# A change to a kernel

A Trainium2 kernel in raw Bass. Each change is traced through the code before it is run; then its result is given, and at the end why.

## The inputs

From the reference program:

~~~python
kernel_name = 'mk_recurrent_d1_jaxref_r4_3ddf59'
~~~

The reference program's inputs, by name, type and shape:

~~~text
L0_attn_hidden_states: float32 [4, 1024, 256]
L0_attn_attn_norm_w: float32 [256]
L0_attn_Wq: float32 [256, 1024]
L0_attn_Wk: float32 [256, 1024]
L0_attn_Wv: float32 [256, 1024]
L0_attn_Wo: float32 [1024, 256]
L0_attn_attn_out_norm_w: float32 [128]
L0_attn_mlp_norm_w: float32 [256]
L0_attn_Wgate: float32 [256, 1024]
L0_attn_Wup: float32 [256, 1024]
L0_attn_Wdown: float32 [1024, 256]
L0_ffn_w_gate: float32 [704, 256]
L0_ffn_w_up: float32 [704, 256]
L0_ffn_w_down: float32 [256, 704]
~~~

## The kernel

This version passes the check below. Parts that the changes do not touch are left out, as marked.

~~~python
from contextlib import ExitStack
import concourse.bass as bass
from concourse import mybir
ALU = mybir.AluOpType
ACT = mybir.ActivationFunctionType
AX_X = mybir.AxisListType.X
F32 = mybir.dt.float32
F32R = mybir.dt.float32r
U32 = mybir.dt.uint32
I32 = mybir.dt.int32
P = 128
BANK = 512
QUAD = 32
QUADS = P // QUAD
# ... lines 15 to 42 left out
def build(nc, x, attn_w, Wq, Wk, Wv, Wo, out_w, mlp_w, Wgate, Wup, Wdown, w_gate, w_up, w_down, out):
    batches, tokens, D = x.shape
    HD = Wq.shape[1]
    H = HD // P
# ... lines 47 to 54 left out
    CH = BANK // P
    TB = CH * P
    HALVES = tokens // TB
    BLOCKS = batches * HALVES
    STEPS = HALVES * H
# ... lines 60 to 62 left out
    WCOLS = KD * HD
    assert batches == 4 and T4 % 2 == 0
    PIECE = INTER // batches
# ... lines 66 to 69 left out
    moved = nc.dram_tensor("moved", (QUADS, P, 2 * CH * QUAD), F32).ap()
    kept_xq, kept_h2 = (nc.dram_tensor(name, (BLOCKS, QUADS, P, KD * CH * QUAD), F32).ap()
                        for name in ("kept_xq", "kept_h2"))
    kept_h4 = nc.dram_tensor("kept_h4", (2, QUADS, P, T4 * QUAD), F32).ap()
# ... lines 74 to 77 left out
    with ctx:
        def sb(name, shape, dt):
            return ctx.enter_context(nc.sbuf_tensor(name, shape, dt))
        def sem(name):
            return ctx.enter_context(nc.semaphore(name))
# ... lines 83 to 142 left out
        small = one.cut(12, CH)
# ... lines 144 to 153 left out
        raw_out = work[:, out_at:out_at + WCOLS].rearrange("p (h n) -> p h n", h=H)
        leaving = one.cut(QUADS, 2, CH * QUAD)
        arriving = r_gate4[:, 0:2 * TB].bitcast(F32).rearrange("p (a i x) -> p a i x", a=QUADS, i=2)
        gu_piece = h_flat[:, 0:2 * PIECE].rearrange("p (i n) -> p i n", i=2)
        def by_quads(tile, k):
            return tile.rearrange("p (c k a t) -> p k c a t", c=CH, k=KD, a=QUADS)[:, k]
        def turned(tile, k):
            return tile.rearrange("p (a k c t) -> p k c a t", a=QUADS, k=KD, c=CH)[:, k]
        def landed(tile, k):
            return tile.rearrange("p (b k c t) -> p k c b t", b=QUADS, k=KD, c=CH)[:, k]
        def turned4_sb(tile):
            return tile.rearrange("p a (f t) -> p f a t", t=QUAD)
        def as_tokens(row):
            return row.rearrange("p (c b t) -> p c b t", c=CH, b=QUADS)
        def in_quads(tile):
            return tile.rearrange("p (a x) -> p a x", a=QUADS)
        k_perm, o_perm = (leaving[:, :, i, :].rearrange("p a (c e) -> p c a e", c=CH) for i in range(2))
        k_landed, o_landed = (arriving[:, :, i, :].rearrange("p a (c e) -> p c a e", c=CH) for i in range(2))
        o_plain = leaving[:, :, 1, :]
        assert CH == QUADS
# ... lines 174 to 191 left out
        hq_in_last = xq_in[:, 0:QUADS * T4 * QUAD].rearrange("p (a x) -> p a x", a=QUADS)
        hqT_last = r_k[:, 0:2 * T4 * P].rearrange("p (a f n) -> p a f n", a=2, f=T4)
        two.at = x2_end
        h4_turned_sb = two.cut(QUADS, T4 * QUAD)
        s_gate = two.cut(TB)
        hq_in = work[:, down4_at:down4_at + QUADS * T4 * QUAD].rearrange("p (a x) -> p a x", a=QUADS)
# ... lines 198 to 204 left out
        ps = ctx.enter_context(nc.psum_tensor("ps", [P, 8, BANK], F32))
        s_const = sem("s_const")
        def split_product(pe, out_ap, weight, activation, kinds, first, last, skip=False):
            for n, (wp, ap) in enumerate(PRODUCTS):
# ... lines 209 to 211 left out
                done = pe.matmul(out_ap, a, b, start=first and n == 0, stop=last and n == 2,
                                 skip_group_check=skip)
            return done
        B_Q, B_K, B_V, B_SCORE, B_STATE, B_O, B_Y = 0, 1, 2, 3, 4, 5, 6
        B_TURN = B_V
        H_BANKS, FIRST_H_BANKS = (B_K, B_SCORE), (B_STATE, B_SCORE)
        LAG, ROLL = 2, 3
        PLAIN = STEPS - LAG - 1
        WARM = 4
        DVE_CENTRES = 1
        FIRST_V_BANKS = (B_O, B_STATE, B_TURN, B_Y)
# ... lines 223 to 225 left out
        W_OUT = 6
        projections = ((Wq, wq), (Wk, wk), (Wv, wv))
        w_loaded = [sem(f"weight_part{i}_loaded") for i in range(len(w_parts) + 1)]
# ... lines 229 to 232 left out
        h2_ready, h2_turned, h2_stored = sem("h2_ready"), sem("h2_turned"), sem("h2_stored")
        x_loaded, xn_ready = sem("x_loaded"), sem("xn_ready")
        first_x = [sem(f"first_x_chunk{c}_loaded") for c in range(CH)]
        centred_by_dve, centred_by_act, diagonal = sem("first_x_centred_by_dve"), sem("first_x_centred_by_act"), sem("factor_diagonal")
        minus_mean = sem("minus_mean_ready")
        ln_arg_ready, ln_root_ready = sem("ln_arg_ready"), sem("ln_root_ready")
        h_ready, h_turned = sem("h_ready"), sem("h_turned")
        hT_hi, hT_ready = sem("hT_hi"), sem("hT_ready")
        q_done, q_ready = sem("q_done"), sem("q_ready")
        k_done, k_ready = sem("k_done"), sem("k_ready")
        v_done, v_ready = sem("v_done"), sem("v_ready")
        k_perm_ready, k_tok_ready = sem("k_perm_ready"), sem("k_tok_ready")
        leaving_clear, moved_out, moved_in = sem("leaving_clear"), sem("moved_out"), sem("moved_in")
        oT_ready, k_turned = sem("oT_ready"), sem("k_turned")
        scores_done, attn_ready = sem("scores_done"), sem("attn_ready")
        ds_done, state_ready = sem("ds_done"), sem("state_ready")
# ... lines 249 to 254 stand in the diff
        attn_cleared = sem("attn_cleared")
        dve1 = sem("dve1_done")
        def updates(j):
            return CH if j < H else CH - 1
        def updates_before(j):
            return sum(updates(i) for i in range(j))
        UPDATES = updates_before(STEPS)
        LNA, LNR, LNY, LNU = 0, 1, 2, 3
        OA, OR, OS, RO = 2, 3, 4, 5
        XA, XR, XS = 6, 7, 8
# ... lines 265 to 270 stand in the diff
        wdown_loaded, wdown_hi, wdown_ready = sem("wdown_loaded"), sem("wdown_hi"), sem("wdown_ready")
        w4_loaded, down4_loaded = sem("w_gate4_loaded"), sem("w_down4_loaded")
        w4_hi, w4_ready = sem("w4_hi"), sem("w4_ready")
        xq_loaded, h2_loaded, xb_loaded = sem("xq_loaded"), sem("h2_loaded"), sem("xb_loaded")
        xT_hi, xT_ready = sem("xT_hi"), sem("xT_ready")
        gate_done, up_done, s_gate_ready = sem("gate_done"), sem("up_done"), sem("silu_gate_ready")
        hm_ready, hm_hi, hmT_ready = sem("hm_ready"), sem("hm_hi"), sem("hmT_ready")
        gate4_done, up4_done, s_gate4_ready = sem("gate4_done"), sem("up4_done"), sem("silu_gate4_ready")
        h4_ready, h4_quantized = sem("h4_ready"), sem("h4_quantized")
        h4_turned, hq_hi, hqT_ready = sem("h4_turned"), sem("hq_hi"), sem("hqT_ready")
        hq_stored, hq_loaded = sem("hq_stored"), sem("hq_loaded")
        out4_done, g4_ready = sem("out4_done"), sem("g4_ready")
        mlp_done, sum_read = sem("mlp_done"), sem("sum_read")
        product_ready, res_ready, out_stored = sem("product_ready"), sem("res_ready"), sem("out_stored")
        dve2 = sem("dve2_done")
        TURNS = 2 * KD
# ... lines 287 to 292 left out
        def piece_transfers(m):
            return QUADS if m < 4 else QUADS * T4 // 2
# ... lines 295 to 305 left out
        with nc.Block() as block:
            @block.sync
            def _(sp):
                for c in range(CH):
                    sp.dma_start(x_in[:, c, :], x_blocks[0][:, c, :]).then_inc(first_x[c], 16)
                def load_weight(i):
                    n, c0, c1 = w_parts[i]
                    w = projections[n][0].rearrange("(k p) n -> p k n", p=P)
                    sp.dma_start(raw_w[n][:, :, c0:c1], w[:, :, c0:c1]).then_inc(w_loaded[i], 16)
                for i in range(W_OUT):
                    load_weight(i)
                def exchange(value, o=None, turned_o=None, again=True):
                    if not again:
                        sp.wait_ge(leaving_clear, 1)
                        sp.wait_ge(k_perm_ready, 1)
                    else:
                        sp.wait_ge(moved_in, 16 * QUADS * (value - 1))
# ... lines 323 to 328 stand in the diff
                        sp.wait_ge(k_tok_ready, value - 1)
                    if turned_o is not None:
                        sp.wait_ge(oT_ready, turned_o)
                    sp.wait_ge(moved_out, 16 * value)
                    for q in range(QUADS):
                        sp.dma_start(arriving[q * QUAD:(q + 1) * QUAD].rearrange("p a i x -> p a (i x)"),
                                     moved[q].rearrange("(a p) x -> p a x", a=QUADS)).then_inc(moved_in, 16)
                def attention_transfers(b, j, first, final):
                    t0, n0 = b * STEPS, b * HALVES
                    h, s = j % H, j // H
                    n = n0 + s
# ... lines 340 to 345 stand in the diff
                            sp.wait_ge(xq_stored, 16 * n)
                        else:
                            sp.wait_ge(h_turned, KD)
                        for i, w in enumerate((Wgate, Wup)):
                            sp.dma_start(gu_piece[:, i, :], w[s * P:(s + 1) * P, b * PIECE:(b + 1) * PIECE])\
                              .then_inc(gu_loaded, 16)
                    if h == CH:
                        sp.wait_ge(x2_ready, n + 1)
                        sp.dma_start(kept[(n + BLOCKS - 1) % BLOCKS], x2).then_inc(x2_stored, 16)
                    if h == CH and 3 <= n <= PIECES:
                        sp.wait_ge(piece_ready, n)
                        sp.dma_start(kept_w4[n - 1], h_flat[:, 0:PIECE4[n - 1]]).then_inc(piece_stored, 16)
                    if h == (CH if n == BLOCKS - 1 else H - 1):
                        if n + 2 < BLOCKS:
                            sp.wait_ge(x_rounded, n + 1)
                            sp.dma_start(x_in, x_blocks[n + 2]).then_inc(x_loaded, 16)
                        sp.wait_ge(xq_ready, n + 1)
                        sp.dma_start(kept_xq[n].rearrange("a p x -> p a x"), in_quads(h_flat)).then_inc(xq_stored, 16)
                    if final and j == STEPS - CH - 1:
# ... lines 365 to 371 stand in the diff
                            sp.dma_start(raw_gate4[:, k, :], kept_w4[2 + k]).then_inc(w4_loaded, 16)
                    if h == CH + 1:
                        sp.wait_ge(h2_turned, n + 1)
                        sp.dma_start(kept_h2[(n + BLOCKS - 1) % BLOCKS].rearrange("a p x -> p a x"), in_quads(h_flat))\
                          .then_inc(h2_stored, 16)
                    if h in (CH + 1, CH + 2) and n < PIECES:
                        if n:
                            sp.wait_ge(piece_ready, n)
                        else:
                            sp.wait_ge(w_ready, W_OUT + 2)
                        load_piece(n, range(QUADS // 2) if h == CH + 1 else range(QUADS // 2, QUADS))
                    if final and j == STEPS - LAG:
                        sp.wait_ge(piece_stored, 16 * (PIECES - 2))
                        sp.wait_ge(xq_ready, BLOCKS)
                        sp.dma_start(raw_down4[0], kept_w4[4]).then_inc(down4_loaded, 16)
                        sp.wait_ge(h2_turned, BLOCKS)
                        sp.dma_start(raw_down4[1], kept_w4[5]).then_inc(down4_loaded, 16)
                def load_piece(m, quads):
                    i, k = PIECE_OF[m]
                    for a in quads:
                        rows = w4_tile[a * QUAD:(a + 1) * QUAD, 0:PIECE4[m]]
                        if i < 2:
                            w = (w_gate, w_up)[i].rearrange("(b p) d -> p b d", p=QUAD)
                            at = k * P + a * QUAD
                            sp.dma_start(rows.rearrange("p (b e) -> p b e", e=QUAD), w[:, :, at:at + QUAD])\
                              .then_inc(piece_loaded, 16)
                            continue
                        w = w_down.rearrange("(b p) f -> p b f", p=QUAD)
                        rows = rows.rearrange("p (f b e) -> p f b e", f=T4 // 2, e=QUAD)
                        for f in range(T4 // 2):
                            at = (k * T4 // 2 + f) * P + a * QUAD
                            if at >= N4:
                                at -= REST4
                            sp.dma_start(rows[:, f], w[:, :, at:at + QUAD]).then_inc(piece_loaded, 16)
                def load_turned(to, quads, done_sem):
                    for q in range(QUADS):
# ... lines 408 to 414 stand in the diff
                    attention_transfers(0, j, True, False)
                for b in range(batches - 1):
                    for j in range(ROLL, STEPS):
                        attention_transfers(b, j, False, False)
                    for j in range(ROLL):
                        attention_transfers(b + 1, j, False, False)
                for j in range(ROLL, STEPS):
                    attention_transfers(batches - 1, j, False, True)
                sp.wait_ge(o_done, batches * STEPS)
                sp.wait_ge(h2_stored, 16 * 2)
                load_turned(h2_in, kept_h2[0], h2_loaded)
                sp.dma_start(raw_wdown, Wdown.rearrange("(f p) n -> p f n", p=P)).then_inc(wdown_loaded, 16)
                sp.wait_ge(xT_ready, KD)
                load_turned(xq_in, kept_xq[1], xq_loaded)
                sp.wait_ge(xT_ready, TURNS)
                load_turned(h2_in, kept_h2[1], h2_loaded)
                def exchange4(m):
# ... lines 432 to 440 left out
                    for q in range(QUADS):
                        sp.dma_start(landing[q * QUAD:(q + 1) * QUAD],
                                     through[q].rearrange("(b p) x -> p b x", b=QUADS)).then_inc(hq_loaded, 16)
# ... lines 444 to 482 left out
            def _(pool):
# ... lines 484 to 492 left out
                pool.wait_ge(w_ready, W_OUT)
                pool.memset(attn, 0.0).then_inc(attn_cleared, 1)
                pool.memset(x2, 0.0).then_inc(x2_summed, 1)
                pool.sem_inc(product_ready, 1)
                for n in range(BLOCKS - 1):
                    pool.wait_ge(sum_read, n + 2)
                    for c in range(CH):
                        pool.wait_ge(g4_ready, n * CH + c + 2)
                        pool.tensor_tensor(res[:, c, :], res[:, c, :], g4[:, c, :], ALU.mult).then_inc(product_ready, 1)
# ... lines 502 to 507 left out
            def _(pe):
# ... lines 509 to 525 left out
                def turn_o(value):
                    pe.wait_ge(o_norm_ready, value)
# ... lines 528 to 540 left out
                for i in range(WARM):
                    pe.matmul(ps[:, B_O, :], leaving[:, 0, 1, :], leaving[:, :, 1, :], start=True, stop=True)
# ... lines 543 to 569 left out
                def gate_up4(n, c, halves=(0, 1), networks=(0, 1)):
                    for e in halves:
# ... lines 572 to 574 left out
                        for w, bank, done_sem in [both[i] for i in networks]:
# ... lines 576 to 580 left out
                            elif n == 0 and c == 0:
                                if e:
                                    pe.wait_ge(o_norm_ready, batches * STEPS)
# ... lines 584 to 594 left out
                def score_and_project(b, j, final):
                    t0, n0 = b * STEPS, b * HALVES
# ... lines 597 to 600 left out
                    pe.wait_ge(k_ready, t0 + j + 1)
                    pe.wait_ge(q_ready, t0 + j + 1)
# ... lines 603 to 615 left out
                    else:
                        pe.wait_ge(k_perm_ready, t0 + j + 1)
# ... lines 618 to 623 left out
                        if (b, j) == (0, 0):
                            pe.wait_ge(w_ready, W_OUT)
                    pe.wait_ge(v_ready, min(CH, STEPS - j) + t0 + j if final else t0 + j + CH)
                    if ahead or h < CH:
                        values(*((1, h, s) if h < CH else (0, h - CH, 1 - s)))
                def attend(b, j, first, final):
                    t0, n0 = b * STEPS, b * HALVES
                    h, s = j % H, j // H
                    ahead = not (final and s == HALVES - 1)
                    half, hv = h // CH, (h % CH) * P
                    pe.wait_ge(k_tok_ready, t0 + j + 1)
                    if j:
                        pe.wait_ge(state_ready, b * UPDATES + updates_before(j))
                    for c in range(updates(j)):
                        done = pe.matmul(ps[:, B_STATE, c * P:(c + 1) * P], k_tok[:, c, :],
                                         v_sb[:, half, c, hv:hv + P], start=True, stop=True)
                    done.then_inc(ds_done, 1)
                    if h == CH - 1 and ahead:
                        pe.wait_ge(h_ready, n0 + s + 1)
                        pe.wait_ge(k_perm_ready, t0 + j + 2)
                        pe.wait_ge(k_ready, t0 + j + 2)
                        turn_h(0)
                        pe.wait_ge(attn_ready, t0 + j + 1)
                        turn_h(1)
# ... lines 648 to 653 stand in the diff
                    for c in range(0 if s else 1, CH):
                        before = carry[:, h, :] if c == 0 else state[:, c - 1, :]
                        if c:
                            pe.wait_ge(state_ready, b * UPDATES + updates_before(j) + c)
                        done = pe.matmul(ps[:, B_O, c * P:(c + 1) * P], qT[:, j % 2, c * P:(c + 1) * P], before,
                                         start=False, stop=True, skip_group_check=True)
                    done.then_inc(o_done, 1)
                    if not first or j >= LAG:
                        if (j - LAG) % H == 0:
                            pe.wait_ge(x2_summed, n0 + s + 1)
                        if first and j - LAG in (0, CH):
                            pe.wait_ge(w_ready, W_OUT + 1 + (j - LAG) // CH)
                        out_projection((j - LAG) % H, t0 + j - 1)
                    if final and j > PLAIN:
                        turn_o(t0 + j)
                for j in range(ROLL):
# ... lines 670 to 672 left out
                for b in range(batches - 1):
# ... lines 674 to 681 left out
                for j in range(ROLL, STEPS):
                    if j > ROLL:
                        score_and_project(batches - 1, j, True)
                    attend(batches - 1, j, False, True)
# ... lines 686 to 751 left out
                pe.wait_ge(attn_ready, batches * STEPS)
                pe.wait_ge(state_ready, batches * UPDATES)
                gate_up4(0, 0, (0,), (1,))
                gate_up4(0, 0, (1,), (0,))
                out_projection(H - 2, batches * STEPS - 1)
                gate_up4(0, 0, (1,), (1,))
                turn_o(batches * STEPS)
# ... lines 759 to 761 left out
                out_projection(H - 1, batches * STEPS)
# ... lines 763 to 786 left out
            def _(act):
                def chunks(t):
                    return t.rearrange("p (c n) -> p c n", c=CH)
                def normed_h(parity, value):
                    act.wait_ge(xn_ready, value)
                    act.wait_ge(gu_ready, value)
                    for c in range(CH):
                        done = act.activation(h_sb[:, c, :], xn[:, parity, c, :], ACT.Copy, scale=small[:, HR, c:c + 1])
                    done.then_inc(h_ready, 1)
                def turned_hi(k, parity, value, banks=H_BANKS):
                    act.wait_ge(h_turned, value)
                    act.activation(hT[:, parity, HI, k, :], ps[:, banks[k], :], ACT.Copy,
                                   scale=nw_attn[:, k:k + 1]).then_inc(hT_hi, 1)
# ... lines 800 to 802 left out
                def copy_q(value, slot):
                    act.wait_ge(q_done, value)
                    act.activation(qT[:, slot, :], ps[:, B_Q, :], ACT.Copy).then_inc(q_ready, 1)
                def copy_k(value):
                    act.wait_ge(k_done, value)
                    act.activation(kT, ps[:, B_K, :], ACT.Copy).then_inc(k_ready, 1)
                def permute_k(value):
                    act.wait_ge(k_done, value)
                    act.activation(k_perm,
                                   ps[:, B_K, :].rearrange("p (c b t) -> p c b t", b=QUADS, t=QUAD), ACT.Copy)\
                       .then_inc(k_perm_ready, 1)
                def copy_v(value, half, c, bank=B_V):
                    act.wait_ge(v_done, value)
                    act.activation(v_sb[:, half, c, :], ps[:, bank, :], ACT.Copy).then_inc(v_ready, 1)
                def o_hi(value):
                    act.wait_ge(oT_ready, value)
                    act.activation(onT[:, HI, :], oT.rearrange("p c n -> p (c n)"), ACT.Copy).then_inc(onT_hi, 1)
                def last_o_hi(value):
                    act.wait_ge(o_turned, value)
                    act.activation(onT[:, HI, :], ps[:, B_TURN, :], ACT.Copy).then_inc(onT_hi, 1)
                def o_root(value):
                    act.wait_ge(o_done, value)
                    for c in range(CH):
                        done = act.activation(squares[:, c, :], ps[:, B_O, c * P:(c + 1) * P], ACT.Square,
                                              accum_out=small[:, OS, c:c + 1])
                    done.then_inc(o_sq_ready, 1)
                    act.wait_ge(o_sq_ready, value)
                    act.activation(small[:, OR, :], small[:, OS, :], ACT.Sqrt, scale=1.0 / P, bias=eps[:, 0:1])\
# ... lines 831 to 836 stand in the diff
                        act.wait_ge(attn_cleared, 1)
                    act.wait_ge(state_ready, before)
                    act.activation(state[:, 0, :], ps[:, B_STATE, 0:P], ACT.Copy).then_inc(state_ready, 1)
                def x2_squares(value):
                    act.wait_ge(x2_summed, value)
                    for c in range(CH):
                        done = act.activation(squares16[:, c, :], x2[:, c, 0:D], ACT.Square,
                                              accum_out=small[:, XS, c:c + 1])
                    done.then_inc(x2_sq_ready, 1)
                def x2_root(value):
                    act.wait_ge(x2_sq_ready, value)
                    act.activation(small[:, XR, :], small[:, XS, :], ACT.Sqrt, scale=1.0 / D, bias=eps[:, 0:1])\
                       .then_inc(x2_root_ready, 1)
                def normed_h2(value, to):
                    act.wait_ge(x2_ready, value)
                    if value <= BLOCKS:
# ... lines 853 to 857 left out
                    for c in range(CH):
                        done = act.activation(to[:, c * D:(c + 1) * D], x2[:, c, 0:D], ACT.Copy, scale=x2[:, c, D:D + 1])
                    done.then_inc(h2_ready, 1)
                def xT_hi_of(n, turns):
                    for r in turns:
# ... lines 863 to 865 left out
                        if k == 0:
                            act.wait_ge(loaded, 16 * QUADS * (n + 1))
                            if n:
                                act.wait_ge(*read)
                            elif r == 0:
                                act.wait_ge(k_done, batches * STEPS)
                        act.activation(as_tokens(to[:, HI, k, :]), landed(src, k), ACT.Copy)\
                           .then_inc(xT_hi, 1)
                def weights4_hi(m, turned_piece):
# ... lines 875 to 878 left out
                    act.activation(to, turned_piece, ACT.Copy).then_inc(w4_hi, 1)
                def weight_hi(i):
                    n, c0, c1 = w_parts[i]
                    act.wait_ge(w_loaded[i], 16)
                    act.activation(projections[n][1][:, HI, :, c0:c1], raw_w[n][:, :, c0:c1], ACT.Copy).then_inc(w_hi, 1)
                def weight_out_hi(i):
                    act.wait_ge(w_loaded[W_OUT], 16)
                    heads = slice(i * CH, (i + 1) * CH)
                    act.activation(wo[:, HI, heads, :], raw_out[:, heads, :], ACT.Copy, scale=nw_out[:, 0:1])\
                       .then_inc(w_hi, 1)
                def wgate_up_hi(b, s):
                    act.wait_ge(gu_loaded, 32 * (b * HALVES + s) + 32)
                    act.activation(r_gate_up[:, HI, :, s, b * PIECE:(b + 1) * PIECE], gu_piece, ACT.Copy,
                                   scale=nw_mlp[:, s:s + 1])\
# ... lines 893 to 901 left out
                for c in range(DVE_CENTRES, CH):
                    done = act.activation(h_sb[:, c, :], x_in[:, c, :], ACT.Identity, bias=small[:, XS, c:c + 1])
# ... lines 904 to 920 left out
                def attention(b, j, first, final):
                    t0, n0 = b * STEPS, b * HALVES
# ... lines 923 to 925 left out
                    if final and last:
                        act.wait_ge(k_turned, 1)
                        act.wait_ge(ds_done, t0 + j)
                        act.activation(k_tok, chunks(ps[:, B_K, :]), ACT.Copy).then_inc(k_tok_ready, 1)
                        last_o_hi(1)
                    else:
                        if not (final and j == STEPS - LAG):
                            act.wait_ge(moved_out, 16 * (t0 + j + 1))
                            permute_k(t0 + j + 2)
                        copy_k(t0 + j + 2)
                        if final and j == STEPS - LAG:
                            xT_hi_of(0, range(KD))
                        if not first or j >= LAG:
                            o_hi(t0 + j - 1)
                        copy_q(t0 + j + 2, (j + 1) % 2)
                    if ahead or h < CH:
                        if (b, j) == (0, 0):
                            act.wait_ge(w_ready, 5)
# ... lines 944 to 951 stand in the diff
                        x2_squares(n0 + s + 1)
                        x2_root(n0 + s + 1)
                    if h == CH - 1 and ahead:
                        turned_hi(0, 1 - s, (n0 + s) * KD + KD + 1)
                        turned_hi(1, 1 - s, (n0 + s) * KD + KD + 2)
                    if h == CH and n0 + s in (1, 2):
                        weights4_hi(n0 + s - 1, h_flat[:, 0:N4])
                    if h == CH:
                        normed_h2(n0 + s + 1, grid_x)
                    if final and j == STEPS - LAG:
                        act.wait_ge(w4_loaded, 16 * KD)
                        act.wait_ge(k_tok_ready, t0 + j + 1)
                        act.wait_ge(oT_ready, t0 + j - 1)
                        for k in range(KD):
                            weights4_hi(2 + k, raw_gate4[:, k, :])
                    if final and last:
                        act.wait_ge(down4_loaded, 32)
                        act.wait_ge(q_done, batches * STEPS)
                        for k in range(2):
# ... lines 971 to 976 stand in the diff
                        normed_h(1 - s, n0 + s + 2)
                for j in range(ROLL):
                    attention(0, j, True, False)
                for b in range(batches - 1):
                    for j in range(ROLL, STEPS):
                        attention(b, j, False, False)
                    for j in range(ROLL):
                        attention(b + 1, j, False, False)
                for j in range(ROLL, STEPS):
                    attention(batches - 1, j, False, True)
                def silu4(n, c, halves=(0, 1)):
                    for e in halves:
                        act.wait_ge(gate4_done, n * 2 * CH + 2 * c + e + 1)
                        act.activation(s_gate4[:, e, :], ps[:, banks4(n, c, e)[0], 0:HALF4], ACT.Silu).then_inc(s_gate4_ready, 1)
                def silu_gate(n, f):
                    act.wait_ge(gate_done, n * FT + f + 1)
                    act.activation(s_gate, ps[:, B_GATE, :], ACT.Silu).then_inc(s_gate_ready, 1)
                def hmT_hi(n, f):
                    act.wait_ge(hm_ready, n * FT + f + 1)
                    act.activation(hmT[:, f % 2, HI, :], hm, ACT.Copy).then_inc(hm_hi, 1)
                def hq(m):
                    act.wait_ge(hq_loaded, 16 * QUADS * (m + 1))
# ... lines 999 to 1003 left out
                    act.activation(to[:, HI, :, :].rearrange("p f (a t) -> p f a t", t=QUAD), turned4_sb(landing), ACT.Copy)\
                       .then_inc(hq_hi, 1)
                def last_hq():
                    for i, (bank, f0, f1) in enumerate(((B_TURN4, 0, FIRST4), (B_OUT4, FIRST4, T4))):
                        act.wait_ge(h4_turned, i + 1)
                        act.wait_ge(out4_done, LAST4 - 1)
                        act.activation(hqT[:, HI, f0:f1, :],
                                       ps[:, bank, 0:(f1 - f0) * P].rearrange("p (f n) -> p f n", n=P), ACT.Copy)\
# ... lines 1012 to 1017 left out
                act.sem_inc(g4_ready, 1)
# ... lines 1019 to 1022 left out
                def wdown_hi_of(i):
# ... lines 1024 to 1026 left out
                    act.activation(wdown[:, HI, part, :], raw_wdown[:, part, :], ACT.Copy).then_inc(wdown_hi, 1)
# ... lines 1028 to 1067 left out
            def _(dve):
# ... lines 1069 to 1071 left out
                def inverse_root(arg, rt, to, mine, arg_ready=None):
                    y, u = small[:, YY, :], small[:, TMP, :]
                    settled(dve.reciprocal(y, small[:, rt, :]), mine)
                    settled(dve.tensor_tensor(u, y, y, ALU.mult), mine)
                    if arg_ready is not None:
                        dve.wait_ge(*arg_ready)
                    settled(dve.scalar_tensor_tensor(u, u, -0.5, small[:, arg, :], ALU.mult, ALU.mult), mine)
                    settled(dve.scalar_tensor_tensor(to, u, 1.5, y, ALU.add, ALU.mult), mine)
                def ln_stats(parity, n, mine):
# ... lines 1081 to 1093 left out
                    dve.tensor_scalar(ln[:, LNA, 1, :], var, 1.0 + EPS, EPS * EPS, ALU.mult, ALU.add)\
                       .then_inc(ln_arg_ready, 1)
                def ln_roots(parity, n, mine):
# ... lines 1097 to 1099 left out
                    settled(dve.tensor_tensor(u, y, y, ALU.mult), mine)
                    settled(dve.scalar_tensor_tensor(u, u, -0.5, ln[:, LNA, :, :], ALU.mult, ALU.mult), mine)
                    settled(dve.scalar_tensor_tensor(ln_factor[:, parity, :, :], u, 1.5, y, ALU.add, ALU.mult), mine)
                def rms_factor(parity, mine):
                    u = ln[:, LNU, 0, :]
                    settled(dve.tensor_tensor(u, ln_factor[:, parity, 0, :], ln_factor[:, parity, 1, :], ALU.mult), mine)
                    settled(dve.tensor_tensor(small[:, HR, :], u, ln[:, LNA, 0, :], ALU.mult), mine)
                def normalize(parity):
                    for c in range(CH):
                        done = dve.tensor_scalar(xn[:, parity, c, :], x_in[:, c, :], mv[:, parity, c, 0:1],
                                                 ln_factor[:, parity, 0, c:c + 1], ALU.subtract, ALU.mult)
                    done.then_inc(xn_ready, 1)
                def turned_lo(k, parity, value, banks=H_BANKS):
                    dve.wait_ge(hT_hi, value)
                    dve.scalar_tensor_tensor(hT[:, parity, LO, k, :], ps[:, banks[k], :], nw_attn[:, k:k + 1],
                                             hT[:, parity, HI, k, :].bitcast(F32), ALU.mult, ALU.subtract)\
# ... lines 1116 to 1129 left out
                def x2_factor(value, mine):
                    dve.wait_ge(x2_root_ready, value)
                    settled(dve.tensor_scalar(small[:, XA, :], small[:, XS, :], 1.0 / D, EPS, ALU.mult, ALU.add), mine)
                    inverse_root(XA, XR, x2[:, :, D], mine)
                    dve.sem_inc(x2_ready, 1)
# ... lines 1135 to 1139 left out
                def weight_out_lo(i):
                    dve.wait_ge(w_hi, W_OUT + i + 1)
                    heads = slice(i * CH, (i + 1) * CH)
                    dve.scalar_tensor_tensor(wo[:, LO, heads, :], raw_out[:, heads, :], nw_out[:, 0:1],
                                             wo[:, HI, heads, :].bitcast(F32), ALU.mult, ALU.subtract).then_inc(w_ready, 1)
                def wgate_up_lo(b, s):
                    dve.wait_ge(gu_hi, b * HALVES + s + 1)
                    hi, lo = (r_gate_up[:, part, :, s, b * PIECE:(b + 1) * PIECE] for part in (HI, LO))
                    dve.scalar_tensor_tensor(lo, gu_piece, nw_mlp[:, s:s + 1], hi.bitcast(F32),
                                             ALU.mult, ALU.subtract).then_inc(gu_ready, 1)
                def groups_of(t):
                    return t.rearrange("p (g e) -> p g e", e=FP4_GROUP)
                def wide(t):
                    return t.rearrange("p (g e) -> p g e", e=1).to_broadcast([P, t.shape[1], FP4_GROUP])
                def fp4_max(data, scale, mine):
                    settled(dve.tensor_reduce(scale[:, 0, :], groups_of(data), AX_X, ALU.max, apply_absolute_value=True),
                            mine)
                def fp4_scales(data, to, scale, mine):
                    m, s_, r = (scale[:, i, :] for i in range(3))
                    settled(dve.tensor_scalar(s_, m, 1.0 / FP4_MAX, MIN_SCALE, ALU.mult, ALU.max), mine)
                    settled(dve.reciprocal(m, s_), mine)
                    settled(dve.tensor_scalar(r, m, 1.0 - 2.0 ** -23, None, ALU.mult), mine)
                    settled(dve.tensor_tensor(groups_of(to), groups_of(data), wide(r), ALU.mult), mine)
                def fp4_grid(data, g, mine):
                    settled(dve.tensor_scalar(g.bitcast(U32), data.bitcast(U32), EXPONENT, None, ALU.bitwise_and), mine)
                    settled(dve.tensor_scalar(g, g, 1.0, 1.5 * 2.0 ** 22, ALU.max, ALU.mult), mine)
                def fp4_add(data, g, mine, op=ALU.add):
                    settled(dve.tensor_tensor(data, data, g, op), mine)
                def fp4_scaled(data, scale):
                    return dve.tensor_tensor(groups_of(data), groups_of(data), wide(scale[:, 1, :]), ALU.mult)
# ... lines 1170 to 1175 left out
                dve.tensor_scalar(small[:, XS, :], mv[:, 0, :, 0], -1.0, None, ALU.mult).then_inc(minus_mean, 1)
                dve.sem_inc(gu_ready, 1)
# ... lines 1178 to 1182 left out
                for c in range(CH):
                    dve.tensor_scalar(factors[:, c, :], ident[:, :], ln_factor[:, 0, 1, c:c + 1], None, ALU.mult)\
# ... lines 1185 to 1192 left out
                def turn_k(value):
                    dve.wait_ge(moved_in, 16 * QUADS * value)
                    dve.transpose(k_tok.rearrange("p c (a d) -> p c a d", a=QUADS), k_landed).then_inc(k_tok_ready, 1)
                def early_extras(b, j, mine):
# ... lines 1197 to 1200 left out
                    if rounds_piece:
                        piece, scale, grid_w = w4_of(n - 1)
# ... lines 1203 to 1209 left out
                    if h == CH and rounds_piece:
                        dve.transpose(h_flat[:, 0:PIECE4[n - 1]].rearrange("p (b t) -> p b t", t=QUAD),
                                      piece.rearrange("p (b t) -> p b t", t=QUAD)).then_inc(piece_ready, 1)
# ... lines 1213 to 1235 left out
                def late_extras(b, j, mine):
# ... lines 1237 to 1240 left out
                    if rounds_piece:
                        piece, scale, grid_w = w4_of(n - 1)
# ... lines 1243 to 1259 left out
                    if h == CH - 1 and rounds_piece:
                        settled(fp4_scaled(piece, scale), mine)
# ... lines 1262 to 1279 left out
                    if h == CH + 3 and n < PIECES:
                        piece, scale, grid_w = w4_of(n)
                        dve.wait_ge(piece_loaded, 16 * sum(piece_transfers(m) for m in range(n + 1)))
                        fp4_max(piece, scale, mine)
                        fp4_scales(piece, piece, scale, mine)
                def weights4_lo(m, turned_piece):
# ... lines 1286 to 1297 left out
                    dve.tensor_scalar(lo[high, last, :].rearrange("p (o n) -> p o n", n=P),
                                      ident[high, :].rearrange("p (o n) -> p o n", o=1)
                                      .to_broadcast([P - REST4, D // P, P]), 0.0, None, ALU.mult)
                    dve.tensor_tensor(hi[high, last, :], turned_piece[high, last, :], hi[high, last, :].bitcast(F32),
                                      ALU.subtract).then_inc(w4_ready, 1)
                def turn_o():
                    dve.transpose(oT.rearrange("p c (a d) -> p c a d", a=QUADS), o_landed).then_inc(oT_ready, 1)
                for i in range(3, W_OUT):
                    weight_lo(i)
                dve.wait_ge(attn_cleared, 1)
                def attention(b, j, first, final, mine):
                    t0, n0 = b * STEPS, b * HALVES
# ... lines 1310 to 1312 left out
                    dve.wait_ge(scores_done, t0 + j + 1)
                    dve.copy_predicated(attn, causal[:, :, :].bitcast(I32).to_broadcast([P, CH, P]),
# ... lines 1315 to 1320 left out
                    if not (final and j == STEPS - 1):
                        turn_k(t0 + j + 1)
                        if not first or j >= LAG:
                            turn_o()
                    early_extras(b, j, mine)
                    if final and j == STEPS - 1:
                        last_o_lo(t0 + j - 1)
                    elif not first or j >= LAG:
                        o_lo(t0 + j - 1)
                    dve.wait_ge(ds_done, t0 + j + 1)
# ... lines 1331 to 1337 left out
                            dve.tensor_tensor(to, share, last, ALU.add).then_inc(state_ready, 1)
                        last = to
                    late_extras(b, j, mine)
                    if final and j == STEPS - 1:
                        for k in range(2):
                            weights4_lo(2 * KD + k, raw_down4[k])
                        last_o_lo(t0 + j)
                    dve.wait_ge(o_root_ready, t0 + j + 1)
                    inverse_root(OA, OR, small[:, RO, :], mine, (o_arg_ready, t0 + j + 1))
                    factor = small[:, RO, :]
                    if final and j >= PLAIN:
                        if j == PLAIN:
                            dve.wait_ge(moved_out, 16 * (t0 + j + 2))
                        else:
                            dve.wait_ge(o_turned, j - PLAIN)
                        dve.tensor_tensor(o_plain, ps[:, B_O, :].rearrange("p (c n) -> p c n", c=CH),
# ... lines 1354 to 1363 stand in the diff
                        k = r % KD
                        to, src = (xqT, xq_in) if r < KD else (h2T, h2_in)
                        done = dve.tensor_tensor(as_tokens(to[:, LO, k, :]), landed(src, k),
                                                 as_tokens(to[:, HI, k, :]).bitcast(F32), ALU.subtract)
                        done.then_inc(xT_ready, 1)
                for j in range(ROLL):
                    attention(0, j, True, False, before)
                for b in range(batches - 1):
                    for j in range(ROLL, STEPS):
                        attention(b, j, False, False, before)
                    for j in range(ROLL):
                        attention(b + 1, j, False, False, before)
                for j in range(ROLL, STEPS):
                    attention(batches - 1, j, False, True, before)
                def settled2(ins, mine):
                    ins.then_inc(dve2, 1)
                    dve.wait_ge(dve2, mine.next())
                def quantize_scale(data, mine):
                    m, s, r = (scale4[:, i, :] for i in range(3))
                    settled2(dve.tensor_reduce(m, groups_of(data), AX_X, ALU.max, apply_absolute_value=True), mine)
                    settled2(dve.tensor_scalar(s, m, 1.0 / FP4_MAX, MIN_SCALE, ALU.mult, ALU.max), mine)
                    settled2(dve.reciprocal(m, s), mine)
                    settled2(dve.tensor_scalar(r, m, 1.0 - 2.0 ** -23, None, ALU.mult), mine)
                def quantize_apply(data, mine):
                    settled2(dve.tensor_tensor(groups_of(data), groups_of(data), wide(scale4[:, 2, :]), ALU.mult), mine)
                def quantize_constants(data, mine):
                    settled2(dve.tensor_scalar(grid4.bitcast(U32), data.bitcast(U32), EXPONENT, None,
                                               ALU.bitwise_and), mine)
                    settled2(dve.tensor_scalar(grid4, grid4, 1.0, 1.5 * 2.0 ** 22, ALU.max, ALU.mult), mine)
# ... lines 1393 to 1397 left out
                def quantize_done(c, m, mine):
                    data, again = h4[:, c % 2, 0:N4], h4[:, c % 2, N4:N4P]
                    settled2(dve.tensor_tensor(groups_of(data), groups_of(data), wide(scale4[:, 1, :]), ALU.mult), mine)
# ... lines 1401 to 1407 left out
                    dve.transpose(to[:, 0:FULL4], data[:, 0:split].rearrange("p (f a t) -> p f a t", a=QUADS, t=QUAD))
                    rest = data[:, split:N4].rearrange("p (d a t) -> p d a t", d=1, t=QUAD)
                    dve.transpose(to[:, FULL4].rearrange("p (d a) t -> p d a t", d=2),
                                  rest.to_broadcast([P, 2, QUADS // 2, QUAD])).then_inc(h4_quantized, 1)
                SCALE_STEPS, ROUND_STEPS = 5, 5
                def mlp_product(n, f):
                    dve.wait_ge(up_done, n * FT + f + 1)
                    dve.wait_ge(s_gate_ready, n * FT + f + 1)
                    dve.tensor_tensor(hm, ps[:, B_UP, :], s_gate, ALU.mult).then_inc(hm_ready, 1)
# ... lines 1417 to 1420 left out
                def product4(n, c, e):
# ... lines 1422 to 1424 left out
                    dve.tensor_tensor(h4[:, c % 2, e * HALF4:(e + 1) * HALF4], ps[:, banks4(n, c, e)[1], 0:HALF4],
                                      s_gate4[:, e, :], ALU.mult).then_inc(h4_ready, 1)
                def hq_lo(m):
                    dve.wait_ge(hq_hi, m + 1)
                    landing, to = hq_homes(m)
                    dve.tensor_tensor(to[:, LO, :, :].rearrange("p f (a t) -> p f a t", t=QUAD), turned4_sb(landing),
                                      to[:, HI, :, :].rearrange("p f (a t) -> p f a t", t=QUAD).bitcast(F32),
# ... lines 1432 to 1438 left out
                dve.sem_inc(sum_read, 1)
                dve.sem_inc(out_stored, 16)
# ... lines 1441 to 1443 left out
                last_o_lo(batches * STEPS)
# ... lines 1445 to 1451 left out
                def networks(n, final):
                    mine = Tally(n * DVE_BLOCK)
                    for c in range(CH):
# ... lines 1455 to 1487 left out
                        if (n, c) == (2, 0):
                            dve.wait_ge(h2_ready, BLOCKS + 1)
                            dve.wait_ge(o_turned, STEPS - PLAIN - 1)
# ... lines 1491 to 1507 left out
                    else:
                        dve.wait_ge(sum_read, n + 2)
                        for c in range(CH):
# ... lines 1511 to 1513 left out
                            settled2(dve.tensor_tensor(res[:, c, :], res[:, c, :], g4[:, c, :], ALU.mult), mine)
# ... lines 1515 to 1540 left out
~~~

## The check

Each version is built for the chip and then run in the instruction-level simulator with its race detector on. The run must end, and the outputs must be finite and agree with the reference within bounds. A version can fail by a data race, a semaphore race, a deadlock, NaN or inf, wrong values, a read of memory that it has not written, or a refusal by the build. The simulator fills memory that was never written with NaN and refuses most reads of bytes that still belong to an earlier tile.

## Change 1, to the kernel above

~~~diff
--- before.py
+++ after.py
@@ -249,6 +249,7 @@
         o_done, o_sq_ready, o_root_ready = sem("o_done"), sem("o_sq_ready"), sem("o_root_ready")
         o_norm_ready, o_turned = sem("o_norm_ready"), sem("o_turned")
         o_arg_ready = sem("o_arg_ready")
+        o_factor_ready, o_norm_by_act = sem("o_factor_ready"), sem("o_norm_by_act")
         onT_hi, onT_ready = sem("onT_hi"), sem("onT_ready")
         y_done, x2_summed, x2_sq_ready = sem("y_done"), sem("x2_summed"), sem("x2_sq_ready")
         x2_root_ready, x2_ready, x2_stored = sem("x2_root_ready"), sem("x2_ready"), sem("x2_stored")
@@ -265,6 +266,7 @@
         HR = 9
         TMP, YY = 10, 11
         NEWTON = 4
+        SHARE = CH // 2
         QUANTIZE = 9
         PIECES = len(PIECE_OF)
         B_GATE, B_UP, B_MLP, B_GATE4, B_UP4, B_TURN4, B_OUT4 = 0, 1, 2, 4, 5, 6, 7
@@ -323,6 +325,7 @@
                         sp.wait_ge(k_perm_ready, value)
                     if o is not None:
                         sp.wait_ge(o_norm_ready, o)
+                        sp.wait_ge(o_norm_by_act, o)
                     sp.dma_start(moved.rearrange("b p x -> p b x"), leaving.rearrange("p b i x -> p b (i x)"))\
                       .then_inc(moved_out, 16)
                     if again:
@@ -340,6 +343,8 @@
                     if not (final and j >= STEPS - LAG):
                         exchange(t0 + j + 2, t0 + j if not first or j else None,
                                  t0 + j - 1 if not first or j >= LAG else None)
+                    if (b, j) == (0, 0):
+                        sp.dma_start(raw_out, Wo.rearrange("(h p) n -> p h n", p=P)).then_inc(w_loaded[W_OUT], 16)
                     if h == 0:
                         sp.wait_ge(gu_ready, n + 1)
                         if n:
@@ -365,7 +370,7 @@
                         sp.wait_ge(xq_stored, 16)
                         sp.wait_ge(x2_summed, BLOCKS)
                         load_turned(xq_in, kept_xq[0], xq_loaded)
-                    if final and j == STEPS - CH:
+                    if final and j == STEPS - CH + 1:
                         sp.wait_ge(piece_stored, 16 * (PIECES - 2))
                         sp.wait_ge(o_done, b * STEPS + STEPS - CH)
                         for k in range(KD):
@@ -408,7 +413,6 @@
                         sp.dma_start(in_quads(to)[q * QUAD:(q + 1) * QUAD],
                                      quads[q].rearrange("(b p) x -> p b x", b=QUADS)).then_inc(done_sem, 16)
                 exchange(1, again=False)
-                sp.dma_start(raw_out, Wo.rearrange("(h p) n -> p h n", p=P)).then_inc(w_loaded[W_OUT], 16)
                 sp.wait_ge(xn_ready, 1)
                 sp.dma_start(x_in, x_blocks[1]).then_inc(x_loaded, 16)
                 for j in range(ROLL):
@@ -648,6 +652,7 @@
                     pe.wait_ge(attn_ready, t0 + j + 1)
                     if not first or j:
                         pe.wait_ge(o_norm_ready, t0 + j)
+                        pe.wait_ge(o_norm_by_act, min(t0 + j, (batches - 1) * STEPS + PLAIN))
                     for c in range(CH):
                         pe.matmul(ps[:, B_O, c * P:(c + 1) * P], attn[:, c, :], v_sb[:, half, c, hv:hv + P],
                                   start=c == 0, stop=s == 0 and c == 0, skip_group_check=True)
@@ -831,6 +836,14 @@
                        .then_inc(o_root_ready, 1)
                     act.activation(small[:, OA, :], small[:, OS, :], ACT.Identity, scale=1.0 / P, bias=eps[:, 0:1])\
                        .then_inc(o_arg_ready, 1)
+                def o_norm_share(value):
+                    act.wait_ge(o_factor_ready, value)
+                    act.wait_ge(moved_out, 16 * (value + 1))
+                    for c in range(SHARE, CH):
+                        done = act.activation(o_perm[:, c, :, :],
+                                              ps[:, B_O, c * P:(c + 1) * P].rearrange("p (a d) -> p a d", a=QUADS),
+                                              ACT.Copy, scale=small[:, RO, c:c + 1])
+                    done.then_inc(o_norm_by_act, 1)
                 def first_state(value, before):
                     act.wait_ge(ds_done, value)
                     if before == 0:
@@ -944,8 +957,8 @@
                         copy_v(t0 + j + CH + 1, *((1, h) if h < CH else (0, h - CH)))
                     if s == 0:
                         first_state(t0 + j + 1, b * UPDATES + updates_before(j))
-                    if first and j < 2:
-                        weight_out_hi(j)
+                    if first and j in (1, 2):
+                        weight_out_hi(j - 1)
                     if h == 1:
                         wgate_up_hi(b, s)
                     if h == 2:
@@ -971,6 +984,8 @@
                             weights4_hi(4 + k, raw_down4[k])
                         last_o_hi(LAG)
                     o_root(t0 + j + 1)
+                    if not (final and j >= PLAIN):
+                        o_norm_share(t0 + j + 1)
                     if h == 0 and ahead:
                         ln_sqrt(n0 + s + 2)
                     if h == 2 and ahead:
@@ -1354,10 +1369,12 @@
                                           factor.rearrange("p (c n) -> p c n", n=1).to_broadcast([P, CH, P]),
                                           ALU.mult).then_inc(o_norm_ready, 1)
                     else:
+                        dve.sem_inc(o_factor_ready, 1)
                         dve.wait_ge(moved_out, 16 * (t0 + j + 2))
-                        dve.tensor_tensor(o_perm, ps[:, B_O, :].rearrange("p (c a d) -> p c a d", c=CH, a=QUADS),
-                                          factor.rearrange("p (c a d) -> p c a d", a=1, d=1)
-                                          .to_broadcast([P, CH, QUADS, QUAD]), ALU.mult).then_inc(o_norm_ready, 1)
+                        dve.tensor_tensor(o_perm[:, 0:SHARE, :, :],
+                                          ps[:, B_O, 0:SHARE * P].rearrange("p (c a d) -> p c a d", c=SHARE, a=QUADS),
+                                          factor[:, 0:SHARE].rearrange("p (c a d) -> p c a d", a=1, d=1)
+                                          .to_broadcast([P, SHARE, QUADS, QUAD]), ALU.mult).then_inc(o_norm_ready, 1)
                 def xT_lo_of(n, turns):
                     for r in turns:
                         dve.wait_ge(xT_hi, n * TURNS + r + 1)
~~~

### Trace

1. The hunks, in order.
   - Two semaphores are added: `o_factor_ready` and `o_norm_by_act`.
   - `SHARE = CH // 2`. CH is BANK // P = 4, so SHARE = 2.
   - `exchange` gains a wait on `o_norm_by_act` before `leaving` is sent.
   - The `raw_out` load gets a new place, after exchange(2) in transfers (0,0).
   - The `raw_gate4` load moves from j = STEPS-4 to j = STEPS-3.
   - The old `raw_out` load after exchange(1) is removed.
   - PE waits on `o_norm_by_act` before it writes B_O.
   - `o_norm_share` on ACT reads ps bank 5, chunks 2 and 3, and `small[:, RO]`, and writes `o_perm` chunks 2 and 3.
   - `weight_out_hi` moves from j = 0, 1 to j = 1, 2.
   - `o_norm_share` is called after `o_root`.
   - DVE increments `o_factor_ready` and narrows its own product to chunks 0 and 1 of bank 5.

2. Does the new semaphore reach every awaited value? ACT increments once per step except `final and j >= PLAIN`. The total is 3*STEPS + PLAIN. PE waits for `min(t0 + j, (batches - 1) * STEPS + PLAIN)`, which never exceeds that total. SP exchanges in the final batch only for j < STEPS-LAG, so the last j is STEPS-3 = PLAIN, with o = t0 + PLAIN. This equals the total. DVE increments `o_factor_ready` under the same complement of the PLAIN branch, so each ACT wait has its increment. The counts close.

3. Can the moved_out wait form a cycle? At (0,0), `o_norm_share(1)` waits for moved_out 32, which exchange(2) raises. Exchange(2) needs k_perm_ready 2, which ACT issued earlier in the same step with `permute_k(t0 + j + 2)`, and it has o = None. At (0,1), exchange(3) needs o_norm_ready 1 and o_norm_by_act 1, both from step 0. A middle step t needs only the normalisation of step t-1. The last shared step, j = PLAIN-1, waits for exchange(t0 + PLAIN + 1), sent at transfers j = PLAIN-1, which exists. This part has no cycle.

4. Is RO settled before ACT reads it? `inverse_root` ends with `settled(..., mine)`, which waits on the DVE's own completion, and `dve.sem_inc(o_factor_ready, 1)` follows. The write has landed. Can the next DVE write of RO overtake the ACT read? It follows `dve.wait_ge(o_root_ready, t0 + j + 1)` of the next step. That root needs the next o_done, and PE writes B_O only after `pe.wait_ge(o_norm_by_act, ...)`. The ordering closes through PE.

5. Are the bytes of `leaving` split correctly? `o_perm` is viewed as p c a e. DVE writes c = 0, 1 and ACT writes c = 2, 3, each with [4, 32] inner shape. The ACT source `"p (a d) -> p a d"` gives [P, 4, 32], and its scale is [P, 1]. Both engines wait until moved_out 16*(t0+j+2) has read the previous contents. The next exchange waits for both semaphores. The strict FIFO of ScalarE makes one increment on the last of its two activations consistent with the existing style. The SBUF side closes.

6. Are the PSUM reads ordered between the engines? DVE does `dve.sem_inc(o_factor_ready, 1)`, then `dve.wait_ge(moved_out, 16 * (t0 + j + 2))`, then reads `ps[:, B_O, 0:SHARE * P]`. ACT does `act.wait_ge(o_factor_ready, value)`, then `act.wait_ge(moved_out, 16 * (value + 1))` with value = t0+j+1, the same threshold. It then reads `ps[:, B_O, c * P:(c + 1) * P]` for c = 2, 3. At (0,0) both are released by moved_out = 32. Nothing makes either wait for the other's read.

7. Do disjoint columns make this safe? B_O is bank 5. Chunks 0 and 1 are columns 0 to 255 and chunks 2 and 3 are columns 256 to 511, all in the same 2 KiB bank on all 128 partitions and four quadrants. The Trainium skill's PSUM page says a ScalarE read with a VectorE read on one bank × quadrant raises PSUM_COLLISION, disjoint columns included, and that colliding readers mostly get wrong data. The data bytes do not conflict, but the bank does. No printed line orders the pair, so the overlap is open at every shared step from the first.

8. Is this already the habit of the printed code? `o_root` reads B_O before DVE, which waits on `o_root_ready`. `turned_lo` waits for `hT_hi`. `silu4` reads `banks4(...)[0]` and `product4` reads `banks4(...)[1]`. In these places the two engines' reads are ordered or name separate bank entries. The new pair departs from that.

9. Does the `raw_out` move break a count? The load is issued after exchange(2). ACT consumes it in `weight_out_hi(0)` at j = 1 and `weight_out_hi(1)` at j = 2. PE needs w_ready W_OUT+1 at j = 2 and, if `first` is true there, W_OUT+2 at j = 6. The DVE calls of `weight_out_lo` are in omitted lines. If one ran in DVE step 0 before `o_factor_ready`, ACT would block in `o_norm_share(1)` and never reach j = 1. The printed lines do not place it, so no deadlock is claimed.

10. Does the later `raw_gate4` load still arrive? SP issues it at j = STEPS-3. ACT waits `act.wait_ge(w4_loaded, 16 * KD)` at j = STEPS-LAG = STEPS-2. The o_done threshold b*STEPS+STEPS-4 is met earlier. Issuing later only delays the overwrite of the older contents. This closes.

11. At the PLAIN boundary, DVE alone reads the whole B_O bank for j >= PLAIN, and PE's clamped wait leaves `o_norm_ready` as the guard. That closes.

12. Weighing. Counts, RO reuse, `o_perm` writes and the exchanges are ordered. The fault left is the pair of simultaneous ACT and DVE reads of bank 5 after one shared release, met first in step 0. Its byte ranges are disjoint and both are reads, so the failure depends on the check treating read against read in one bank as a conflict. The omitted `weight_out_lo` placement is a weaker possible deadlock. The forecast is a PSUM bank conflict, with real doubt.

Verdict before the run: it fails with a data race (chance of passing: 45 in 100).

### Result

The version failed with a data race.

~~~text
PsumBankConflict: PSUM bank conflict (core 0): Activation READ(ps) and the earlier DVE READ(ps) both use PSUM bank 5, partitions 0-31, and nothing orders them: the earlier instruction is DVE instruction #52 and engine Activation is only synchronized with DVE instructions through #51.
Prior Instruction I-11186 : DVE TensorTensor wait:S[moved_out]>=32 out=[dt.float32@work_set+16604:[[17500, 128], [32, 2], [256, 4], [1, 32]]] in=[dt.float32@ps_set+2560:[[4096, 128], [1, 256]], dt.float32@work_set+14320:[[17500, 128], [1, 2], [0, 4], [0, 32]]] op=AluOpType.mult  update:S[o_norm_ready]++1
Current Instruction I-8715 : ACT Activation wait:S[moved_out]>=32 out=[dt.float32@work_set+16668:[[17500, 128], [256, 4], [1, 32]]] in=[dt.float32@ps_set+2816:[[4096, 128], [1, 128]], 0, dt.float32@work_set+14322:[[17500, 128], [1, 1]], 0] func=ActivationFunctionType.Copy 
~~~

## Trying a fix

Steps 6 and 7 found it. Bank 5 is `B_O`; DVE #52 reads its 256 columns at +2560 and the Activation its 128 at +2816, both under `moved_out>=32`. The `o_factor_ready` increment orders ACT only through #51. ACT must also wait for `o_norm_ready`, which #52 raises.

~~~diff
--- before.py
+++ after.py
@@ -840,4 +840,5 @@
                     act.wait_ge(o_factor_ready, value)
                     act.wait_ge(moved_out, 16 * (value + 1))
+                    act.wait_ge(o_norm_ready, value)
                     for c in range(SHARE, CH):
                         done = act.activation(o_perm[:, c, :, :],
~~~

Every shared DVE read now finishes before ACT reads bank 5, and PE's existing waits order the next use. No new cycle follows: after `o_factor_ready` DVE waits only for the `moved_out` count that ACT awaits too. The next `o_norm_ready` increment follows ACT's next root. The main doubts are the left-out `weight_out_lo` calls against the moved `weight_out_hi`, and the moved loads' buffers. DVE did finish step 0, which eases the first. Chance of passing: 84 in 100.

The patched version passed the check.

The pass confirms that one wait orders the two reads of bank 5 and brings no deadlock in the simulator; the patched version was not run on a chip. It cures the fault and keeps the column split. It gives up the overlap of the two engines' reads of the bank, so the two halves of one product are formed one after the other. DVE does not wait at once for ACT's half, so that half can still overlap DVE's later work. The waits on `o_factor_ready` and `moved_out` in `o_norm_share` are now implied.

## Why change 1 failed

The deciding rule is the one that step 7 takes from the Trainium skill's PSUM page: engines are kept apart per bank × quadrant, reads against reads included. Before the change DVE alone formed the whole product, after `o_root_ready`, so ACT's squares had already finished with the bank. A chip would be harmed whenever the two reads overlap. This kernel was not run on a chip.

The trace in hindsight. Step 6, with step 7's bank rule, decided it. Step 11 is false: "DVE alone reads the whole B_O bank for j >= PLAIN". `o_root(t0 + j + 1)` is unconditional, so ACT's squares read B_O there as well; `o_root_ready` orders them before DVE's product.

Step 9's claim that PE needs W_OUT+2 "at j = 6" requires `first` to be true there, and PE's early calls are left out, so it rests on an unseen line. Its `weight_out_lo` doubt also rested on left-out lines. The patched version keeps the changed order of the weights and ran to its end, so that doubt is settled for the simulator. Step 12's doubt about read against read is settled by the message.

To carry over. When one PSUM bank's evacuation is split between ScalarE and VectorE by columns, check that wherever the two touch the same quadrant, one engine's read starts only after the other's has completed, through a wait on an increment attached to that read or through a chain of waits that follows its completion. Disjoint columns and a signal given before that read order nothing in the bank.
